# Setup-phase PSUM placement of the convolution tap transposes, with the waits around it, in a fused grouped-conv and adaptive FFN kernel

A Trainium2 kernel in raw Bass, reviewed for correctness before it was run.

## The reference

~~~python
import numpy as np
import jax
import jax.numpy as jnp
def _softmax(x, axis=-1):
    return jax.nn.softmax(x, axis=axis)
def _gelu(x):
    return jax.nn.gelu(x, approximate=True)
def _silu(x):
    return jax.nn.silu(x)
def _sigmoid(x):
    return jax.nn.sigmoid(x)
def _layernorm(x, axis=-1, eps=1e-05):
    m = jnp.mean(x, axis=axis, keepdims=True)
    v = jnp.var(x, axis=axis, keepdims=True)
    return (x - m) / jnp.sqrt(v + eps)
def _scatter_add(tgt, idx, src, axis=0):
    return tgt.at[idx].add(src)
def _segment_sum(src, seg, n):
    return jax.ops.segment_sum(src, seg, n)
kernel_name = 'mk_adaln_ffn_d1_seqx_r4_71960d'
def setup_inputs(seed: int=0):
    np.random.seed(seed)
    _w = jnp.asarray
    def _rec_inputs():
        import jax
        import jax.numpy as jnp
        _rk = jax.random.key(seed)
        x = -0.000125 + 0.9999 * jax.random.normal(jax.random.fold_in(_rk, 1), (64, 64, 1024), jnp.float32)
        _lenS = 64 - jax.random.randint(jax.random.fold_in(_rk, 7), (64,), 0, max(1, 64 // 4) + 1, jnp.int32)
        _lenS2 = 64 - jax.random.randint(jax.random.fold_in(_rk, 8), (64,), 0, max(1, 64 // 4) + 1, jnp.int32)
        cond_128 = 0.0061147 + 1.02565 * jax.random.normal(jax.random.fold_in(_rk, 11), (64, 128), jnp.float32)
        fside_S_0 = -0.022604 + 0.987366 * jax.random.normal(jax.random.fold_in(_rk, 12), (64,), jnp.float32)
        return (x, cond_128, fside_S_0)
    x, cond_128, fside_S_0 = _rec_inputs()
    def _L0_cond_setup():
        import jax, jax.numpy as jnp
        import numpy as np
        from jax import lax
        N, C_IN, L = (32, 64, 1024)
        C_OUT, K, GROUPS = (64, 9, 4)
        C_DIM, PAD, STRIDE = (128, 4, 1)
        key = jax.random.key(seed)
        k1, k2, k3, k4, k5 = jax.random.split(key, 5)
        x = jax.random.normal(k1, (N, C_IN, L), dtype=jnp.float32)
        c = jax.random.normal(k2, (N, C_DIM), dtype=jnp.float32)
        weight = jax.random.normal(k3, (C_OUT, C_IN // GROUPS, K), dtype=jnp.float32)
        c_weight = jax.random.normal(k4, (C_OUT, C_DIM), dtype=jnp.float32)
        bias = jax.random.normal(k5, (C_OUT,), dtype=jnp.float32)
        return {'x': x, 'c': c, 'weight': weight, 'c_weight': c_weight, 'bias': bias}
    _L0_cond_all = _L0_cond_setup()
    _L0_cond_in = {k: v for k, v in _L0_cond_all.items() if k in ('weight', 'c_weight')}
    del _L0_cond_all
    def _L0_ffn_setup():
        import jax, jax.numpy as jnp
        import numpy as np
        C_CLAMP = 0.5
        EPS = 1e-06
        key = jax.random.key(seed)
        ks = jax.random.split(key, 6)
        B_, S, D, O, R, E = (4, 512, 1024, 1024, 16, 8)
        x = jax.random.normal(ks[0], (B_, S, D), dtype=jnp.float32)
        W = jax.random.normal(ks[1], (O, D), dtype=jnp.float32) * (1.0 / np.sqrt(D))
        b = jax.random.normal(ks[2], (O,), dtype=jnp.float32) * 0.01
        A = jax.random.normal(ks[3], (E, D, R), dtype=jnp.float32) * (1.0 / np.sqrt(D))
        Bm = jax.random.normal(ks[4], (E, R, O), dtype=jnp.float32) * (1.0 / np.sqrt(R))
        p_scores = jax.random.uniform(ks[5], (E,), dtype=jnp.float32)
        return {'x': x, 'W': W, 'b': b, 'A': A, 'B': Bm, 'p_scores': p_scores}
    _L0_ffn_all = _L0_ffn_setup()
    _L0_ffn_in = {k: v for k, v in _L0_ffn_all.items() if k in ('W', 'b', 'A', 'B', 'p_scores')}
    del _L0_ffn_all
    return {'x': x, 'cond_128': cond_128, 'fside_S_0': fside_S_0, 'L0_cond_weight': _L0_cond_in['weight'], 'L0_cond_c_weight': _L0_cond_in['c_weight'], 'L0_ffn_W': _L0_ffn_in['W'], 'L0_ffn_b': _L0_ffn_in['b'], 'L0_ffn_A': _L0_ffn_in['A'], 'L0_ffn_B': _L0_ffn_in['B'], 'L0_ffn_p_scores': _L0_ffn_in['p_scores']}
def reference(x, cond_128, fside_S_0, L0_cond_weight, L0_cond_c_weight, L0_ffn_W, L0_ffn_b, L0_ffn_A, L0_ffn_B, L0_ffn_p_scores):
    import jax
    import jax.numpy as jnp
    def _L0_cond_ref(x, c, weight, c_weight, bias):
        import jax, jax.numpy as jnp
        import numpy as np
        from jax import lax
        N, C_IN, L = (32, 64, 1024)
        C_OUT, K, GROUPS = (64, 9, 4)
        C_DIM, PAD, STRIDE = (128, 4, 1)
        out = lax.conv_general_dilated(x, weight, window_strides=(STRIDE,), padding=[(PAD, PAD)], dimension_numbers=('NCH', 'OIH', 'NCH'), feature_group_count=GROUPS)
        ctx = jnp.einsum('nd,od->no', c, c_weight)
        out = out + ctx[:, :, None] + bias[None, :, None]
        return out
    def _L0_ffn_ref(x, W, b, A, B, p_scores):
        import jax, jax.numpy as jnp
        import numpy as np
        C_CLAMP = 0.5
        EPS = 1e-06
        z = jnp.einsum('bsd,od->bso', x, W) + b
        u = jnp.einsum('bsd,edr->ebsr', x, A)
        m = jnp.einsum('ebsr,ero,e->bso', u, B, p_scores)
        norm_z = jnp.linalg.norm(z, axis=-1, keepdims=True)
        norm_m = jnp.linalg.norm(m, axis=-1, keepdims=True)
        gamma = jnp.minimum(C_CLAMP * norm_z / (norm_m + EPS), 1.0)
        return z + gamma * m
    x = x + _L0_ffn_ref(_L0_cond_ref(x, cond_128, L0_cond_weight, L0_cond_c_weight, fside_S_0), L0_ffn_W, L0_ffn_b, L0_ffn_A, L0_ffn_B, L0_ffn_p_scores)
    return x
_drawn_inputs = setup_inputs
def setup_inputs(seed=0):
    import zlib
    import numpy as np
    out = dict(_drawn_inputs(seed))
    spreads = {}
    factors = {'L0_ffn_b': 64.0}
    for name, (base, spread) in spreads.items():
        noise = np.random.default_rng([zlib.crc32(name.encode()), seed]).standard_normal(out[name].shape)
        drawn = base * np.exp(spread * noise) if base else spread * noise
        out[name] = jnp.asarray(drawn.astype(out[name].dtype))
    for name, factor in factors.items():
        out[name] = (out[name] * factor).astype(out[name].dtype)
    return out
~~~

## The kernel before

This version failed with a data race:

~~~text
PsumBankConflict: PSUM bank conflict (core 0): Activation READ(side) and the earlier PE WRITE(side) both use PSUM bank 7, partitions 0-31, and nothing orders them: the earlier instruction is PE instruction #11 and engine Activation is only synchronized with PE instructions through #2. Two engines may not access one 2048-byte PSUM bank within the same 32-partition quadrant at the same time, reads included and whether or not their bytes overlap (here partitions 0-15 on PE and 0-127 on Activation): the bank is one single-ported RAM per partition and the hardware does not arbitrate. On trn2 the NEFF runs to completion and NRT reports TRAINIUM_NC_ERROR_TYPE_PSUM_COLLISION (NRT_EXEC_COMPLETED_WITH_ERR, code 1004), a colliding read can return corrupted data and a colliding Activation or DVE write is mostly dropped; measured for every pairing of a PE write, an Activation read or write and a DVE read or write in one block, clean across quadrants and across banks. Order the two with a semaphore wait, or put them on different banks. (neuron-cc's scheduler fences such pairs, in a pass concourse does not run; Tile serializes the accesses to each PSUM bank.)
Prior Instruction I-238 :  PE Matmult out=[dt.float32@side_set+256:[[512, 16], [1, 64]]] in=[dt.float32@ident_set:[[128, 64], [1, 64]], dt.float32@conv_nat_set:[[144, 64], [9, 16]]] start_tensor_calc=True stop_tensor_calc=True tile_size=(64, 32) tile_position=(0, 0)  update:S[small_turned]++1
[cut]
~~~

~~~python
from contextlib import ExitStack
import concourse.bass as bass
from concourse import mybir
F32 = mybir.dt.float32
F32R = mybir.dt.float32r
BF16 = mybir.dt.bfloat16
ALU = mybir.AluOpType
ACT = mybir.ActivationFunctionType
AX_X = mybir.AxisListType.X
P = 128
BANK = 512
C_CLAMP = 0.5
EPS = 1e-6
def build(nc, x, cond, bias, conv_w, cond_w, ffn_w, ffn_b, ffn_a, ffn_bm, p_scores, out):
    N, C, L = x.shape
    CO, CI, K = conv_w.shape
    G = C // CI
    OG = CO // G
    PAD = K // 2
    S = P // CI
    J = L // S
    D = cond.shape[1]
    O = ffn_w.shape[0]
    E, _, R = ffn_a.shape
    ER = E * R
    NB = 4
    W2 = NB * C // P
    NT = NB // W2
    STEPS = N // NB
    XP = L + 2 * PAD
    JE = J + 2
    OB = O // P
    H = O // BANK
    SLOTS = 2 * S + S - 1
    assert J == P and OG * S == P and ER == P and S == 2 * PAD and H == 2 and G == NB == 4
    x_tiles = x.rearrange("(t w n) c l -> (t w) (n c) l", w=W2, n=NT)
    out_tiles = out.rearrange("(t w n) c l -> (t w) (n c) l", w=W2, n=NT)
    with ExitStack() as ctx:
        def sb(name, shape, dt=F32):
            return ctx.enter_context(nc.sbuf_tensor(name, shape, dt))
        def sem(name):
            return ctx.enter_context(nc.semaphore(name))
        wt_hi, wt_lo = (sb(f"wt_{h}", [P, S, O], F32R) for h in ("hi", "lo"))
        a_hi, a_lo = (sb(f"a_{h}", [P, S, ER], F32R) for h in ("hi", "lo"))
        pb_hi, pb_lo = (sb(f"pb_{h}", [P, O], F32R) for h in ("hi", "lo"))
        toep_hi, toep_lo = (sb(f"toep_{h}", [P, G, 2, P], F32R) for h in ("hi", "lo"))
        row_add = sb("row_add", [P, G, N])
        b_rows = sb("b_rows", [P, O])
        x_in = sb("x_in", [P, W2, XP])
        x_keep = sb("x_keep", [P, 2, W2, L])
        xT = sb("xT", [P, NB * G, S, CI])
        xs_hi, xs_lo = (sb(f"xs_{h}", [P, G, NB, JE], F32R) for h in ("hi", "lo"))
        y = sb("y", [P, G, NB, J])
        yT_hi, yT_lo = (sb(f"yT_{h}", [P, 2, S, W2 * P], F32R) for h in ("hi", "lo"))
        u_hi, u_lo = (sb(f"u_{h}", [P, W2 * P], F32R) for h in ("hi", "lo"))
        zb = sb("zb", [P, W2, O])
        squares = sb("squares", [P, O], BF16)
        ident = sb("ident", [P, P])
        same_i = sb("same_i", [P, CI])
        same_ng = sb("same_ng", [P, P // CI])
        edge_l = sb("edge_l", [P, W2, S, CI])
        half = sb("half", [P, 2])
        ssq = sb("ssq", [P, W2, 2])
        norms = sb("norms", [P, W2, 2])
        den = sb("den", [P, W2])
        rden = sb("rden", [P, W2])
        gamma = sb("gamma", [P, W2])
        shifts = zb[0:CI, :, :].rearrange("p w c -> p (w c)")[:, 0:SLOTS * CO].rearrange(
            "p (m o) -> p m o", o=CO)
        conv_nat = sb("conv_nat", [CO, CI * K])
        cond_nat = sb("cond_nat", [N, D])
        cond_w_nat = sb("cond_w_nat", [CO, D])
        condT = sb("condT", [D, N + CO])
        cw_wide = y[:, 2, :, :].rearrange("p (g a) j -> p g (a j)", g=G).rearrange("p g (q o) -> p g q o", q=S)
        bias_wide = y[0:1, 3, :, :].rearrange("p (g a) j -> p g (a j)", g=G).rearrange(
            "p g (q o) -> p g q o", q=S)
        bias_nat = sb("bias_nat", [1, CO])
        ones = sb("ones", [1, N])
        p_col = sb("p_col", [P, 1])
        a_nat = sb("a_nat", [P, E, S * R])
        toep_nat = y[:, 0:2, :, :].rearrange("p c n j -> p c (n j)")
        w_slots = [x_keep[:, 1, 0, :], x_keep[:, 1, 1, :], zb[:, 0, :], zb[:, 1, :]]
        b_nat = sb("b_nat", [P, O])
        z_ps = ctx.enter_context(nc.psum_tensor("z_ps", [P, H, BANK], F32))
        m_ps = ctx.enter_context(nc.psum_tensor("m_ps", [P, H, BANK], F32))
        ring = [ctx.enter_context(nc.psum_tensor(f"ring{i}", [P, BANK], F32)) for i in range(3)]
        side = ctx.enter_context(nc.psum_tensor("side", [P, BANK], F32))
        w_banks = [z_ps[:, 0, :], z_ps[:, 1, :], m_ps[:, 0, :], m_ps[:, 1, :]]
        small_loaded, b_rows_loaded = sem("small_loaded"), sem("b_rows_loaded")
        a_loaded, b_loaded = sem("a_loaded"), sem("b_loaded")
        w_loaded = [sem(f"w_loaded{i}") for i in range(len(w_slots))]
        ident_zero, ident_ready, masks_ready = sem("ident_zero"), sem("ident_ready"), sem("masks_ready")
        consts_set, pads_zero = sem("consts_set"), sem("pads_zero")
        small_turned, small_copied = sem("small_turned"), sem("small_copied")
        shifts_ready, toep_loaded = sem("shifts_ready"), sem("toep_loaded")
        row_add_sum, toep_hi_ready, toep_ready = sem("row_add_sum"), sem("toep_hi_ready"), sem("toep_ready")
        w_turned, w_hi_ready, w_ready = sem("w_turned"), sem("w_hi_ready"), sem("w_ready")
        a_hi_ready, pb_scaled, pb_hi_ready, ab_ready = (
            sem(s) for s in ("a_hi_ready", "pb_scaled", "pb_hi_ready", "ab_ready"))
        t1_done, t2_done, edge_done, conv_done, t3_done = (
            sem(s) for s in ("t1_done", "t2_done", "edge_done", "conv_done", "t3_done"))
        u_done, z_done, m_done = sem("u_done"), sem("z_done"), sem("m_done")
        t1_copied, t2_hi, edge_hi, t3_hi, u_hi_ready = (
            sem(s) for s in ("t1_copied", "t2_hi", "edge_hi", "t3_hi", "u_hi_ready"))
        squared = sem("squared")
        edge_l_ready, t2_lo, edge_lo, conv_biased, t3_lo, u_lo_ready = (
            sem(s) for s in ("edge_l_ready", "t2_lo", "edge_lo", "conv_biased", "t3_lo", "u_lo_ready"))
        z_biased, gamma_steps, out_ready = sem("z_biased"), sem("gamma_steps"), sem("out_ready")
        z_free, m_free = sem("z_free"), sem("m_free")
        x_kept = sem("x_kept")
        x_added, norms_ready = sem("x_added"), sem("norms_ready")
        x_loaded = [sem(f"x_loaded{w}") for w in range(W2)]
        stored = [[sem(f"stored{s}{w}") for w in range(W2)] for s in range(2)]
        block = ctx.enter_context(nc.Block())
        def steps(engine, step):
            with engine.Fori(0, STEPS // 2 - 1) as pair:
                step(pair * 2 + 1, 1, pair + 1)
                step(pair * 2 + 2, 0, pair + 1)
            step(STEPS - 1, 1, STEPS // 2)
        @block.sync
        def _(sp):
            def load_x(tile, w):
                sp.dma_start(x_in[:, w, PAD:PAD + L],
                             x_tiles[bass.ds(tile, 1), :, :].rearrange("a p l -> (a p) l")
                             ).then_inc(x_loaded[w], 16)
            def snapped(value):
                return value if isinstance(value, int) else sp.snap(value)
            def load_w(ob):
                sp.dma_start(w_slots[ob % 4], ffn_w[ob * P:(ob + 1) * P, :]).then_inc(w_loaded[ob % 4], 16)
            for w in range(W2):
                sp.sem_inc(stored[1][w], 16)
            sp.dma_start(conv_nat[:, :], conv_w.rearrange("o i k -> o (i k)")).then_inc(small_loaded, 16)
            sp.dma_start(cond_nat[:, :], cond).then_inc(small_loaded, 16)
            sp.dma_start(cond_w_nat[:, :], cond_w).then_inc(small_loaded, 16)
            sp.dma_start(bias_nat[:, :], bias.rearrange("(a o) -> a o", a=1)).then_inc(small_loaded, 16)
            for e in range(E):
                sp.dma_start(p_col[e * R:(e + 1) * R, :],
                             p_scores[e:e + 1].rearrange("(a b) -> a b", a=1).partition_broadcast(R)
                             ).then_inc(small_loaded, 16)
            for w in range(W2):
                load_x(w, w)
            for ob in range(2):
                load_w(ob)
            sp.dma_start(a_nat[:, :, :], ffn_a.rearrange("e (j q) r -> j e (q r)", q=S)).then_inc(a_loaded, 16)
            sp.dma_start(b_nat[:, :], ffn_bm.rearrange("e r o -> (e r) o")).then_inc(b_loaded, 16)
            sp.dma_start(b_rows[:, :], ffn_b.rearrange("(a o) -> a o", a=1).partition_broadcast(P)
                         ).then_inc(b_rows_loaded, 16)
            sp.wait_ge(shifts_ready, 3)
            for s in range(S):
                for c in range(2):
                    m = 2 * S - 1 - S * c - s
                    sp.dma_start(toep_nat[s * CI:(s + 1) * CI, c, :],
                                 shifts[:, m:m + S, :].rearrange("i m o -> i (m o)")).then_inc(toep_loaded, 16)
            sp.wait_ge(toep_loaded, 16 * 2 * S)
            for ob in range(2, 4):
                load_w(ob)
            for ob in range(4, OB):
                sp.wait_ge(w_turned, 2 * (ob - 4) + 2)
                load_w(ob)
            def load_next(t):
                for w in range(W2):
                    tile, read, used = (snapped(v) for v in (W2 * t + W2 + w, 4 * t + 2 * w + 2, W2 * t + w + 1))
                    sp.wait_ge(t1_done, read)
                    sp.wait_ge(edge_l_ready, used)
                    sp.wait_ge(x_kept, used)
                    load_x(tile, w)
            def store(f, par, w):
                tile, whole = (snapped(v) for v in (W2 * f + w, W2 * f + w + 1))
                sp.wait_ge(out_ready, whole)
                sp.dma_start(out_tiles[bass.ds(tile, 1), :, :].rearrange("a p l -> (a p) l"),
                             x_keep[:, par, w, :]).then_inc(stored[par][w], 16)
            load_next(0)
            with sp.Fori(0, STEPS // 2 - 1) as pair:
                for par in (1, 0):
                    t = pair * 2 + (2 - par)
                    load_next(t)
                    for w in range(W2):
                        store(t - 1, 1 - par, w)
            for w in range(W2):
                store(STEPS - 2, 0, w)
            for w in range(W2):
                store(STEPS - 1, 1, w)
            for w in range(W2):
                sp.wait_ge(stored[0][w], 16 * (STEPS // 2))
                sp.wait_ge(stored[1][w], 16 * (STEPS // 2) + 16)
        @block.tensor
        def _(pe):
            def three(ps, pairs, first=True, last=True):
                for i, (lh, ll, rh, rl) in enumerate(pairs):
                    for k, (a, b) in enumerate(((lh, rh), (lh, rl), (ll, rh))):
                        mm = pe.matmul(ps, a, b, start=(first and i == 0 and k == 0),
                                       stop=(last and i == len(pairs) - 1 and k == 2))
                return mm
            def ring_free(use, t):
                kind, n = divmod((use - 3) % 16, 4)
                if use < 3:
                    if isinstance(t, int) and t == 0:
                        return
                    pe.wait_ge(t3_lo, 4 * t - 4 + n + 1)
                else:
                    pe.wait_ge((t1_copied, t2_lo, conv_biased, t3_lo)[kind], 4 * t + n + 1)
            def t1(t, k):
                w, half_s = divmod(k, 2)
                bank = ring[k % 3]
                if half_s == 0:
                    pe.wait_ge(x_loaded[w], 16 * t + 16)
                ring_free(k, t)
                for a in range(4):
                    s = 4 * half_s + a
                    tr = pe.transpose(bank[:, a * P:(a + 1) * P], x_in[:, w, s:s + S * (J - 1) + 1:S],
                                      ident[:, :])
                tr.then_inc(t1_done, 1)
            def t2(t, n):
                bank = ring[(4 + n) % 3]
                pe.wait_ge(t1_copied, 4 * t + 2 * (n // NT) + 2)
                ring_free(4 + n, t)
                for g in range(G):
                    tr = pe.transpose(bank[:, g * P:(g + 1) * P],
                                      xT[:, n * G + g, :, :].rearrange("p s i -> p (s i)"), ident[:, :])
                tr.then_inc(t2_done, 1)
            def edge(t):
                pe.wait_ge(edge_l_ready, W2 * t + W2)
                if not (isinstance(t, int) and t == 0):
                    pe.wait_ge(u_lo_ready, t)
                for w in range(W2):
                    mm = pe.matmul(side[:, 256 + 8 * w:256 + 8 * w + 8],
                                   edge_l[:, w, :, :].rearrange("p s i -> p (s i)"), same_ng[:, :],
                                   start=True, stop=True)
                mm.then_inc(edge_done, 1)
            def conv(t, g):
                bank = ring[(8 + g) % 3]
                if g == 0:
                    pe.wait_ge(t2_lo, 4 * t + 4)
                    pe.wait_ge(edge_lo, t + 1)
                ring_free(8 + g, t)
                three(bank[:, :].rearrange("p (n j) -> p n j", n=NB),
                      [(toep_hi[:, g, c, :], toep_lo[:, g, c, :],
                        xs_hi[:, g, :, c:c + J], xs_lo[:, g, :, c:c + J]) for c in range(2)]
                      ).then_inc(conv_done, 1)
            def t3(t, g):
                bank = ring[(12 + g) % 3]
                pe.wait_ge(conv_biased, 4 * t + g + 1)
                ring_free(12 + g, t)
                for n in range(NB):
                    tr = pe.transpose(bank[:, n * P:(n + 1) * P], y[:, g, n, :], ident[:, :])
                tr.then_inc(t3_done, 1)
            def u(f, par):
                pe.wait_ge(t3_lo, 4 * f + 4)
                pe.wait_ge(edge_lo, f + 1)
                three(side[:, 0:W2 * P],
                      [(a_hi[:, q, :], a_lo[:, q, :], yT_hi[:, par, q, :], yT_lo[:, par, q, :])
                       for q in range(S)]).then_inc(u_done, 1)
            def z(f, par, w, h, part):
                if part == 0:
                    pe.wait_ge(z_free, 4 * f + 2 * w + h + 1)
                rows, cols = slice(w * P, (w + 1) * P), slice(h * BANK, (h + 1) * BANK)
                mm = three(z_ps[:, h, :],
                           [(yT_hi[:, par, q, rows], yT_lo[:, par, q, rows],
                             wt_hi[:, q, cols], wt_lo[:, q, cols]) for q in (2 * part, 2 * part + 1)],
                           first=(part == 0), last=(part == 3))
                if part == 3:
                    mm.then_inc(z_done, 1)
            def m(f, w):
                if w == 0:
                    pe.wait_ge(u_lo_ready, f + 1)
                pe.wait_ge(m_free, W2 * f + w + 1)
                rows = slice(w * P, (w + 1) * P)
                for h in range(H):
                    cols = slice(h * BANK, (h + 1) * BANK)
                    mm = three(m_ps[:, h, :],
                               [(u_hi[:, rows], u_lo[:, rows], pb_hi[:, cols], pb_lo[:, cols])])
                mm.then_inc(m_done, 1)
            pe.wait_ge(ident_ready, 1)
            pe.wait_ge(small_loaded, 16 * (4 + E))
            pe.transpose(side[:, 0:N], cond_nat[:, :], ident[0:N, 0:N])
            pe.transpose(side[:, N:N + CO], cond_w_nat[:, :], ident[0:CO, 0:CO]).then_inc(small_turned, 1)
            taps = conv_nat[:, :].rearrange("o (i k) -> o k i", k=K)
            for slot in range(K):
                bank, at = (ring[0], slot) if slot < 8 else (side, 4)
                mm = pe.matmul(bank[0:CI, at * CO:(at + 1) * CO], taps[:, K - 1 - slot, :],
                               ident[0:CO, 0:CO], start=True, stop=True)
            mm.then_inc(small_turned, 1)
            pe.wait_ge(small_copied, 3)
            for g in range(G):
                pe.matmul(side[:, N * g:N * (g + 1)], cw_wide[:, g, :, :].rearrange("d q o -> d (q o)"),
                          condT[:, 0:N], start=True, stop=False)
                mm = pe.matmul(side[:, N * g:N * (g + 1)],
                               bias_wide[:, g, :, :].rearrange("d q o -> d (q o)"), ones[:, :],
                               start=False, stop=True)
            mm.then_inc(row_add_sum, 1)
            pe.wait_ge(shifts_ready, 2)
            pe.wait_ge(pads_zero, 1)
            for k in range(4):
                t1(0, k)
            for n in range(NB):
                t2(0, n)
            pe.wait_ge(masks_ready, 1)
            pe.wait_ge(shifts_ready, 3)
            edge(0)
            def turn_w(ob, h):
                k = 2 * ob + h
                if h == 0:
                    pe.wait_ge(w_loaded[ob % 4], 16 * (ob // 4 + 1))
                if k >= 4:
                    pe.wait_ge(w_ready, k - 3)
                for a in range(4):
                    q = 4 * h + a
                    tr = pe.transpose(w_banks[k % 4][:, a * P:(a + 1) * P],
                                      w_slots[ob % 4][:, q:q + S * (J - 1) + 1:S], ident[:, :])
                tr.then_inc(w_turned, 1)
            for ob in range(2):
                for h in range(2):
                    turn_w(ob, h)
            pe.wait_ge(toep_ready, 2)
            for g in range(G):
                conv(0, g)
                turn_w(2 + g // 2, g % 2)
            for g in range(G):
                t3(0, g)
                turn_w(4 + g // 2, g % 2)
            for ob in range(6, OB):
                for h in range(2):
                    turn_w(ob, h)
            pe.wait_ge(w_ready, 2 * OB)
            pe.wait_ge(ab_ready, 2)
            def step(t, par, turn):
                f, fp = t - 1, 1 - par
                t1(t, 0)
                t1(t, 1)
                u(f, fp)
                z(f, fp, 0, 0, 0)
                t1(t, 2)
                z(f, fp, 0, 0, 1)
                t1(t, 3)
                z(f, fp, 0, 0, 2)
                t2(t, 0)
                z(f, fp, 0, 0, 3)
                t2(t, 1)
                z(f, fp, 0, 1, 0)
                t2(t, 2)
                z(f, fp, 0, 1, 1)
                t2(t, 3)
                edge(t)
                z(f, fp, 0, 1, 2)
                z(f, fp, 0, 1, 3)
                conv(t, 0)
                m(f, 0)
                conv(t, 1)
                z(f, fp, 1, 0, 0)
                conv(t, 2)
                z(f, fp, 1, 0, 1)
                conv(t, 3)
                z(f, fp, 1, 0, 2)
                t3(t, 0)
                z(f, fp, 1, 0, 3)
                t3(t, 1)
                z(f, fp, 1, 1, 0)
                t3(t, 2)
                z(f, fp, 1, 1, 1)
                t3(t, 3)
                z(f, fp, 1, 1, 2)
                z(f, fp, 1, 1, 3)
                m(f, 1)
            steps(pe, step)
            u(STEPS - 1, 1)
            for w in range(W2):
                for h in range(H):
                    for part in range(4):
                        z(STEPS - 1, 1, w, h, part)
                m(STEPS - 1, w)
        @block.scalar
        def _(act):
            def copy(dst, src):
                return act.activation(dst, src, ACT.Copy)
            def t1_copy(t, k):
                act.wait_ge(t1_done, 4 * t + k + 1)
                w, half_s = divmod(k, 2)
                tile = xT[:, NT * G * w:NT * G * (w + 1), 4 * half_s:4 * half_s + 4, :]
                copy(tile.rearrange("p a s i -> p s a i"),
                     ring[k % 3][:, :].rearrange("p (s a i) -> p s a i", s=4, i=CI)).then_inc(t1_copied, 1)
            def t2_high(t, n):
                act.wait_ge(t2_done, 4 * t + n + 1)
                copy(xs_hi[:, :, n, 0:J],
                     ring[(4 + n) % 3][:, :].rearrange("p (g j) -> p g j", g=G)).then_inc(t2_hi, 1)
            def edge_high(t):
                act.wait_ge(edge_done, t + 1)
                copy(xs_hi[:, :, :, J].rearrange("p g n -> p n g"),
                     side[:, 256:272].rearrange("p (n g) -> p n g", n=NB)).then_inc(edge_hi, 1)
            def t3_high(t, par, g):
                act.wait_ge(t3_done, 4 * t + g + 1)
                yv = yT_hi[:, par, :, :].rearrange("p q (n g o) -> p g n q o", n=NB, g=G)
                copy(yv[:, g, :, :, :],
                     ring[(12 + g) % 3][:, :].rearrange("p (n q o) -> p n q o", n=NB, q=S)).then_inc(t3_hi, 1)
            def u_high(f):
                act.wait_ge(u_done, f + 1)
                copy(u_hi[:, :], side[:, 0:W2 * P]).then_inc(u_hi_ready, 1)
            def square_z(f, w):
                act.wait_ge(z_biased, 4 * f + 2 * w + 2)
                act.activation(squares[:, :], zb[:, w, :], ACT.Square,
                               accum_out=ssq[:, w, 0:1]).then_inc(squared, 1)
            def square_m(f, w):
                act.wait_ge(m_done, W2 * f + w + 1)
                act.activation(squares[:, :], m_ps[:, :, :].rearrange("p h c -> p (h c)"), ACT.Square,
                               accum_out=ssq[:, w, 1:2]).then_inc(squared, 1)
            act.wait_ge(small_turned, 1)
            copy(condT[:, :], side[0:D, 0:N + CO]).then_inc(small_copied, 1)
            act.wait_ge(row_add_sum, 1)
            copy(row_add[:, :, :], side[:, 0:G * N].rearrange("p (g n) -> p g n", g=G)).then_inc(shifts_ready, 1)
            for k in range(4):
                t1_copy(0, k)
            for n in range(NB):
                t2_high(0, n)
            edge_high(0)
            def w_high(k):
                ob, h = divmod(k, 2)
                act.wait_ge(w_turned, k + 1)
                copy(wt_hi[:, 4 * h:4 * h + 4, ob * P:(ob + 1) * P],
                     w_banks[k % 4].rearrange("p (q o) -> p q o", q=4)).then_inc(w_hi_ready, 1)
            act.wait_ge(toep_loaded, 16 * 2 * S)
            for c in range(2):
                copy(toep_hi[:, :, c, :].rearrange("p g (q o) -> p g q o", q=S),
                     toep_nat[:, c, :].rearrange("p (q g o) -> p g q o", q=S, g=G)).then_inc(toep_hi_ready, 1)
            for k in range(2 * OB - 4):
                if k >= 8:
                    t3_high(0, 0, k - 8)
                w_high(k)
            for k in range(2 * OB - 4, 2 * OB):
                w_high(k)
            act.wait_ge(a_loaded, 16)
            copy(a_hi[:, :, :].rearrange("p q (e r) -> p q e r", e=E),
                 a_nat[:, :, :].rearrange("p e (q r) -> p q e r", q=S)).then_inc(a_hi_ready, 1)
            act.wait_ge(pb_scaled, 1)
            copy(pb_hi[:, :], b_nat[:, :]).then_inc(pb_hi_ready, 1)
            def step(t, par, turn):
                f = t - 1
                t1_copy(t, 0)
                t1_copy(t, 1)
                u_high(f)
                t1_copy(t, 2)
                t1_copy(t, 3)
                for n in range(NB):
                    t2_high(t, n)
                edge_high(t)
                square_z(f, 0)
                square_m(f, 0)
                for g in range(G):
                    t3_high(t, par, g)
                square_z(f, 1)
                square_m(f, 1)
            steps(act, step)
            u_high(STEPS - 1)
            for w in range(W2):
                square_z(STEPS - 1, w)
                square_m(STEPS - 1, w)
        @block.vector
        def _(dve):
            def rest(dst, whole, high):
                return dve.tensor_tensor(dst, whole, high.bitcast(F32), ALU.subtract)
            def edge_left(t, w):
                if not (isinstance(t, int) and t == 0):
                    dve.wait_ge(edge_done, t)
                dve.wait_ge(x_loaded[w], 16 * t + 16)
                dve.tensor_tensor(edge_l[:, w, :, :],
                                  x_in[:, w, L:L + S].unsqueeze(2).to_broadcast([P, S, CI]),
                                  same_i[:, :].unsqueeze(1).to_broadcast([P, S, CI]),
                                  ALU.mult).then_inc(edge_l_ready, 1)
            def keep_x(t, par, w, stores):
                dve.wait_ge(x_loaded[w], 16 * t + 16)
                if stores is not None:
                    dve.wait_ge(stored[par][w], 16 * stores)
                dve.tensor_copy(x_keep[:, par, w, :], x_in[:, w, PAD:PAD + L]).then_inc(x_kept, 1)
            def t2_low(t, n):
                dve.wait_ge(t2_hi, 4 * t + n + 1)
                rest(xs_lo[:, :, n, 0:J], ring[(4 + n) % 3][:, :].rearrange("p (g j) -> p g j", g=G),
                     xs_hi[:, :, n, 0:J]).then_inc(t2_lo, 1)
            def edge_low(t):
                dve.wait_ge(edge_hi, t + 1)
                rest(xs_lo[:, :, :, J].rearrange("p g n -> p n g"),
                     side[:, 256:272].rearrange("p (n g) -> p n g", n=NB),
                     xs_hi[:, :, :, J].rearrange("p g n -> p n g")).then_inc(edge_lo, 1)
            def conv_bias(t, g):
                dve.wait_ge(conv_done, 4 * t + g + 1)
                dve.tensor_tensor(y[:, g, :, :],
                                  ring[(8 + g) % 3][:, :].rearrange("p (n j) -> p n j", n=NB),
                                  row_add[:, g, bass.ds(t * NB, NB)].unsqueeze(2).to_broadcast([P, NB, J]),
                                  ALU.add).then_inc(conv_biased, 1)
            def t3_low(t, par, g):
                dve.wait_ge(t3_hi, 4 * t + g + 1)
                lo, hi = (v[:, par, :, :].rearrange("p q (n g o) -> p g n q o", n=NB, g=G)[:, g, :, :, :]
                          for v in (yT_lo, yT_hi))
                rest(lo, ring[(12 + g) % 3][:, :].rearrange("p (n q o) -> p n q o", n=NB, q=S),
                     hi).then_inc(t3_lo, 1)
            def u_low(f):
                dve.wait_ge(u_hi_ready, f + 1)
                rest(u_lo[:, :], side[:, 0:W2 * P], u_hi[:, :]).then_inc(u_lo_ready, 1)
            def z_bias(f, w, h):
                dve.wait_ge(z_done, 4 * f + 2 * w + h + 1)
                cols = slice(h * BANK, (h + 1) * BANK)
                dve.tensor_tensor(zb[:, w, cols], z_ps[:, h, :], b_rows[:, cols],
                                  ALU.add).then_inc(z_biased, 1)
                dve.wait_ge(z_biased, 4 * f + 2 * w + h + 1)
                dve.sem_inc(z_free, 1)
            def finish(f, par, w):
                tile = W2 * f + w
                dve.wait_ge(norms_ready, tile + 1)
                dve.tensor_scalar(den[:, w:w + 1], norms[:, w, 1:2], EPS, 1 / C_CLAMP,
                                  ALU.add, ALU.mult).then_inc(gamma_steps, 1)
                dve.wait_ge(gamma_steps, 3 * tile + 1)
                dve.reciprocal(rden[:, w:w + 1], den[:, w:w + 1]).then_inc(gamma_steps, 1)
                dve.wait_ge(gamma_steps, 3 * tile + 2)
                dve.tensor_scalar(gamma[:, w:w + 1], norms[:, w, 0:1], rden[:, w:w + 1], 1.0,
                                  ALU.mult, ALU.min).then_inc(gamma_steps, 1)
                dve.wait_ge(gamma_steps, 3 * tile + 3)
                dve.wait_ge(x_added, tile + 1)
                dve.scalar_tensor_tensor(x_keep[:, par, w, :], m_ps[:, :, :].rearrange("p h c -> p (h c)"),
                                         gamma[:, w:w + 1], x_keep[:, par, w, :],
                                         ALU.mult, ALU.add).then_inc(out_ready, 1)
                dve.wait_ge(out_ready, tile + 1)
                dve.sem_inc(m_free, 1)
            dve.sem_inc(z_free, 2)
            dve.sem_inc(m_free, 1)
            dve.memset(x_in[:, :, 0:PAD], 0.0)
            dve.memset(x_in[:, :, PAD + L:XP], 0.0)
            dve.memset(half[:, :], 0.5)
            dve.memset(ones[:, :], 1.0).then_inc(pads_zero, 1)
            dve.memset(shifts[:, :, :], 0.0).then_inc(consts_set, 1)
            dve.wait_ge(ident_ready, 1)
            dve.tensor_reduce(same_i[:, :], ident[:, :].rearrange("p (a i) -> p i a", i=CI), AX_X, ALU.add)
            dve.tensor_reduce(same_ng[:, :], ident[:, :].rearrange("p (a i) -> p a i", i=CI), AX_X,
                              ALU.add).then_inc(masks_ready, 1)
            dve.wait_ge(small_loaded, 16 * (4 + E))
            dve.tensor_copy(bias_wide[:, :, :, :],
                            bias_nat[:, :].rearrange("a (g o) -> a g o", g=G).unsqueeze(2)
                            .to_broadcast([1, G, S, OG])).then_inc(small_copied, 1)
            dve.wait_ge(small_copied, 2)
            dve.tensor_copy(cw_wide[:, :, :, :],
                            condT[:, N:N + CO].rearrange("d (g o) -> d g o", g=G).unsqueeze(2)
                            .to_broadcast([D, G, S, OG])).then_inc(small_copied, 1)
            dve.wait_ge(small_turned, 2)
            dve.wait_ge(consts_set, 1)
            dve.tensor_copy(shifts[:, S - 1:2 * S - 1, :],
                            ring[0][0:CI, :].rearrange("p (s o) -> p s o", s=8)).then_inc(shifts_ready, 1)
            dve.tensor_copy(shifts[:, 2 * S - 1, :], side[0:CI, 4 * CO:5 * CO]).then_inc(shifts_ready, 1)
            dve.wait_ge(masks_ready, 1)
            for w in range(W2):
                edge_left(0, w)
                keep_x(0, 0, w, None)
            for n in range(NB):
                t2_low(0, n)
            edge_low(0)
            for c in range(2):
                dve.wait_ge(toep_hi_ready, c + 1)
                rest(toep_lo[:, :, c, :].rearrange("p g (q o) -> p g q o", q=S),
                     toep_nat[:, c, :].rearrange("p (q g o) -> p g q o", q=S, g=G),
                     toep_hi[:, :, c, :].rearrange("p g (q o) -> p g q o", q=S)).then_inc(toep_ready, 1)
            def w_low(k):
                ob, h = divmod(k, 2)
                dve.wait_ge(w_hi_ready, k + 1)
                dst = (slice(None), slice(4 * h, 4 * h + 4), slice(ob * P, (ob + 1) * P))
                rest(wt_lo[dst], w_banks[k % 4].rearrange("p (q o) -> p q o", q=4),
                     wt_hi[dst]).then_inc(w_ready, 1)
            for k in range(4):
                w_low(k)
            dve.wait_ge(toep_ready, 2)
            for g in range(G):
                conv_bias(0, g)
                w_low(4 + g)
            for g in range(G):
                t3_low(0, 0, g)
                w_low(8 + g)
            for k in range(12, 2 * OB):
                w_low(k)
            dve.wait_ge(a_hi_ready, 1)
            rest(a_lo[:, :, :].rearrange("p q (e r) -> p q e r", e=E),
                 a_nat[:, :, :].rearrange("p e (q r) -> p q e r", q=S),
                 a_hi[:, :, :].rearrange("p q (e r) -> p q e r", e=E)).then_inc(ab_ready, 1)
            dve.wait_ge(b_loaded, 16)
            dve.tensor_scalar(b_nat[:, :], b_nat[:, :], p_col[:, :], None, ALU.mult).then_inc(pb_scaled, 1)
            dve.wait_ge(pb_hi_ready, 1)
            rest(pb_lo[:, :], b_nat[:, :], pb_hi[:, :]).then_inc(ab_ready, 1)
            dve.wait_ge(b_rows_loaded, 16)
            def step(t, par, turn):
                f = t - 1
                edge_left(t, 0)
                keep_x(t, par, 0, turn)
                u_low(f)
                edge_left(t, 1)
                t2_low(t, 0)
                keep_x(t, par, 1, turn)
                z_bias(f, 0, 0)
                for n in range(1, NB):
                    t2_low(t, n)
                edge_low(t)
                z_bias(f, 0, 1)
                conv_bias(t, 0)
                conv_bias(t, 1)
                conv_bias(t, 2)
                finish(f, 1 - par, 0)
                conv_bias(t, 3)
                t3_low(t, par, 0)
                z_bias(f, 1, 0)
                for g in range(1, G):
                    t3_low(t, par, g)
                z_bias(f, 1, 1)
                finish(f, 1 - par, 1)
            steps(dve, step)
            u_low(STEPS - 1)
            for w in range(W2):
                for h in range(H):
                    z_bias(STEPS - 1, w, h)
                finish(STEPS - 1, 1, w)
        @block.gpsimd
        def _(pool):
            def add_x(f, par, w):
                pool.wait_ge(z_biased, 4 * f + 2 * w + 2)
                pool.tensor_tensor(x_keep[:, par, w, :], x_keep[:, par, w, :], zb[:, w, :],
                                   ALU.add).then_inc(x_added, 1)
            def roots(f, w):
                pool.wait_ge(squared, 4 * f + 2 * w + 2)
                pool.tensor_tensor(norms[:, w, :], ssq[:, w, :], half[:, :], ALU.pow).then_inc(norms_ready, 1)
            pool.memset(ident[:, :], 0.0).then_inc(ident_zero, 1)
            pool.wait_ge(ident_zero, 1)
            pool.affine_select(out=ident[:, :], in_=ident[:, :], compare_op=ALU.not_equal, fill=1.0, base=0,
                               pattern=[[-1, P]], channel_multiplier=1).then_inc(ident_ready, 1)
            pool.wait_ge(pads_zero, 1)
            with pool.Fori(0, STEPS // 2 - 1) as pair:
                for par in (1, 0):
                    t = pair * 2 + (2 - par)
                    for w in range(W2):
                        add_x(t - 1, 1 - par, w)
                        roots(t - 1, w)
            for f, par in ((STEPS - 2, 0), (STEPS - 1, 1)):
                for w in range(W2):
                    add_x(f, par, w)
                    roots(f, w)
_INS = ["x", "cond_128", "fside_S_0", "L0_cond_weight", "L0_cond_c_weight", "L0_ffn_W", "L0_ffn_b",
        "L0_ffn_A", "L0_ffn_B", "L0_ffn_p_scores"]
def kernel(**inputs):
    import numpy as np
    import concourse.bacc as bacc
    from concourse.bass_utils import run_bass_kernel_spmd
    nc = bacc.Bacc("TRN2", target_bir_lowering=False, num_devices=1)
    arrays, args = {}, []
    for name in _INS:
        a = np.ascontiguousarray(inputs[name])
        arrays[f"in_{name}"] = a
        args.append(nc.dram_tensor(f"in_{name}", a.shape, mybir.dt.from_np(a.dtype), kind="ExternalInput").ap())
    shape = inputs["x"].shape
    out = nc.dram_tensor("out", shape, F32, kind="ExternalOutput").ap()
    build(nc, *args, out)
    r = run_bass_kernel_spmd(nc, [arrays], core_ids=[0])
    return r.results[0]["out"]
~~~

## The change

The nine convolution taps are transposed on TensorE at start-up and copied into `shifts`, from which the Toeplitz weights are built. The ninth tap now goes to `ring[1]`, so before `edge(0)` `side` holds only the conditioning transposes and the row sums. TensorE waits for all three `shifts_ready` increments before its first ring transpose, so the start-up readers of the ring banks and of `side` have finished before those banks are reused.

~~~diff
--- before.py
+++ after.py
@@ -275,9 +275,9 @@
             pe.transpose(side[:, 0:N], cond_nat[:, :], ident[0:N, 0:N])
             pe.transpose(side[:, N:N + CO], cond_w_nat[:, :], ident[0:CO, 0:CO]).then_inc(small_turned, 1)
             taps = conv_nat[:, :].rearrange("o (i k) -> o k i", k=K)
             for slot in range(K):
-                bank, at = (ring[0], slot) if slot < 8 else (side, 4)
+                bank, at = ring[slot // 8], slot % 8
                 mm = pe.matmul(bank[0:CI, at * CO:(at + 1) * CO], taps[:, K - 1 - slot, :],
                                ident[0:CO, 0:CO], start=True, stop=True)
             mm.then_inc(small_turned, 1)
             pe.wait_ge(small_copied, 3)
@@ -287,16 +287,15 @@
                 mm = pe.matmul(side[:, N * g:N * (g + 1)],
                                bias_wide[:, g, :, :].rearrange("d q o -> d (q o)"), ones[:, :],
                                start=False, stop=True)
             mm.then_inc(row_add_sum, 1)
-            pe.wait_ge(shifts_ready, 2)
+            pe.wait_ge(shifts_ready, 3)
             pe.wait_ge(pads_zero, 1)
             for k in range(4):
                 t1(0, k)
             for n in range(NB):
                 t2(0, n)
             pe.wait_ge(masks_ready, 1)
-            pe.wait_ge(shifts_ready, 3)
             edge(0)
             def turn_w(ob, h):
                 k = 2 * ob + h
                 if h == 0:
@@ -539,9 +538,9 @@
             dve.wait_ge(small_turned, 2)
             dve.wait_ge(consts_set, 1)
             dve.tensor_copy(shifts[:, S - 1:2 * S - 1, :],
                             ring[0][0:CI, :].rearrange("p (s o) -> p s o", s=8)).then_inc(shifts_ready, 1)
-            dve.tensor_copy(shifts[:, 2 * S - 1, :], side[0:CI, 4 * CO:5 * CO]).then_inc(shifts_ready, 1)
+            dve.tensor_copy(shifts[:, 2 * S - 1, :], ring[1][0:CI, 0:CO]).then_inc(shifts_ready, 1)
             dve.wait_ge(masks_ready, 1)
             for w in range(W2):
                 edge_left(0, w)
                 keep_x(0, 0, w, None)
~~~

## The check

The check is the build for the chip, then a run in the instruction-level simulator with its race detector on. The run must end, and the outputs must be finite and agree with the reference within bounds. The ways it can end:

A. it passes
B. a data race: two accesses to the same memory (SBUF, PSUM or DRAM) that nothing orders, a PSUM bank conflict among them
C. a semaphore race: a wait that different increments can meet, or an increment or clear that is not ordered with a wait and can change what the wait sees
D. deadlock or hang: instructions wait on each other for ever, whether the build finds the cycle, the simulator stops, or the run times out
E. NaN or inf turns up in an output or on the way
F. wrong values: finite, but they differ from the reference by more than the check allows
G. a read of memory that was never written or still holds another tile's data, or an access out of bounds
H. the build refuses the kernel: no space, an operand or instruction that the hardware rules do not allow, or a check of the builder such as low-precision accumulation
I. the chip stops the program with an error

## The review, before the run

**The edited setup.** `side` receives two transposes, and ACT reads them after `small_turned` 1. PE writes `side` again only after `pe.wait_ge(small_copied, 3)`. That count is ACT's condT copy plus DVE's two wide copies, so all three are needed. No tap lands in `side` any more, which removes the reported conflict.

Taps 0–7 go to `ring[0]` and tap 8 to `ring[1]`. DVE reads both after `small_turned` 2. `shifts_ready` totals 3 (one ACT, two DVE). Both waiters, PE and SP, now ask for 3, so the sum is unambiguous. `t1(0, k)` and `edge(0)` start after those reads. Safe. No cycle: nothing that yields the three increments depends on later PE work.

**Aliases.** `shifts` lies in `zb`, and `load_w(2)` follows the full `toep_loaded` wait. `toep_nat` lies in `y`; `conv_bias(0, g)` follows `toep_ready` 2. `w_slots[0:2]` lie in `x_keep` parity 1, which is rewritten only in step 1, after every `w_low`. Safe.

**side in the loop.** `edge(t)` waits `u_lo_ready` t, and `u(f)` waits `edge_lo` f+1. Each covers the ACT and DVE readers. Safe.

**z_ps and m_ps.** `z_free` starts at 2 and `m_free` at 1, and each wait names the previous reader of the bank. ACT's `square_m` precedes DVE's `finish` through `squared` and `norms_ready`. Safe.

**SBUF reuse.** `xT`, `xs`, `y`, `yT` and `u` are rewritten only after a later PE completion. `x_keep` waits on `stored`; parity 1 carries the initial 16, and the final waits of 128 and 144 match eight stores each. Safe.

**Ring banks.** This place deserves the least trust. Sixteen uses per step go to `ring[use % 3]`, and the numbering restarts at 0 each step. Within a step, the user three places back had the same bank, so `(use - 3) % 16` is right. Across the step boundary it is not, because 16 is not a multiple of 3.

- Use 15 is `t3(t-1, 3)`: bank 15 % 3 = 0.
- Use 0 is `t1(t, 0)`: bank 0.
- `ring_free(0, t)` computes (0 − 3) % 16 = 13, so kind 3 and n = 1. It waits `t3_lo` ≥ 4t − 4 + 2, which covers use 13 in bank 1.
- Use 1 waits for use 14 and needs 13. Use 2 waits for 15 and needs 14. Both are covered.

So `t1(t, 0)` may overwrite `ring[0]` before ACT's `t3_high(t-1, par, 3)` and DVE's `t3_low(t-1, par, 3)` have read it.

Other waits do not close the gap. After `t3(t-1, 3)`, PE runs two z parts with no wait. It then runs `m(f, 1)`, whose `m_free` ≥ 2f + 2 is met by `finish(f, ·, 0)`. DVE issues that before `conv_bias(t-1, 3)` and before all `t3_low` calls of that step. `x_loaded[0]` traces only to early work of step t−1. The wait that would suffice, `pe.wait_ge(t3_lo, 4 * f + 4)` in `u`, comes after `t1(t, 0)` and `t1(t, 1)`.

At t = 1 the setup's `ab_ready` 2 covers everything. The first exposed trip is t = 2: the wait is `t3_lo` ≥ 6, and 8 is needed.

In time, the 18 matmuls between the two accesses probably let the readers finish, so values would likely be right. The earlier report, however, judges by established synchronisation ("only synchronized with PE instructions through #2"). The Trainium skill's PSUM page also says that a TensorE write and another engine's read in one bank and quadrant need ordering. A lenient detector that credits the semaphore's current value would miss this.

**Layout and numerics.** Tap index 8c + s − q, the edge column at J, the three-term float32r products and gamma all agree with the reference. The unused column 129 of `xs` is never read.

Chances: A 17%, B 74%, C 2%, D 2%, E 1%, F 1%, G 1%, H 1%, I 1%.

Forecast: B

## The result

The version failed with a data race.

~~~text
RaceCondition: Single-core race (core 0)
WRITE(squares) without proper synchronization with prior op WRITE(squares) which is Activation instruction #46, but this WRITE is only synchronized with Activation instructions through #45.
Prior Instruction I-1508 : ACT Activation wait:S[z_biased]>=R[Activation_tmp_1505] out=[dt.bfloat16@squares_set:[[1024, 128], [1, 1024]], dt.float32@ssq_set:[[4, 128], [1, 1]]] in=[dt.float32@zb_set:[[2048, 128], [1, 1024]], 0, 1, 0] func=ActivationFunctionType.Square  update:S[squared]++1
Current Instruction I-1514 : ACT Activation wait:S[m_done]>=R[Activation_tmp_1511] out=[dt.bfloat16@squares_set:[[1024, 128], [1, 1024]], dt.float32@ssq_set+1:[[4, 128], [1, 1]]] in=[dt.float32@m_ps_set:[[1024, 128], [1, 1024]], 0, 1, 0] func=ActivationFunctionType.Square  update:S[squared]++1
~~~

## The repair

A later version passed the same check. Against the failing version:

~~~diff
--- before.py
+++ after.py
@@ -192,13 +192,11 @@
                                        stop=(last and i == len(pairs) - 1 and k == 2))
                 return mm
             def ring_free(use, t):
-                kind, n = divmod((use - 3) % 16, 4)
-                if use < 3:
-                    if isinstance(t, int) and t == 0:
-                        return
-                    pe.wait_ge(t3_lo, 4 * t - 4 + n + 1)
-                else:
+                if use >= 3:
+                    kind, n = divmod(use - 3, 4)
                     pe.wait_ge((t1_copied, t2_lo, conv_biased, t3_lo)[kind], 4 * t + n + 1)
+                elif not (isinstance(t, int) and t == 0):
+                    pe.wait_ge(t3_lo, 4 * t - 4 + (4, 2, 3)[use])
             def t1(t, k):
                 w, half_s = divmod(k, 2)
                 bank = ring[k % 3]
@@ -398,6 +396,7 @@
                 act.activation(squares[:, :], zb[:, w, :], ACT.Square,
                                accum_out=ssq[:, w, 0:1]).then_inc(squared, 1)
             def square_m(f, w):
+                act.wait_ge(squared, 4 * f + 2 * w + 1)
                 act.wait_ge(m_done, W2 * f + w + 1)
                 act.activation(squares[:, :], m_ps[:, :, :].rearrange("p h c -> p (h c)"), ACT.Square,
                                accum_out=ssq[:, w, 1:2]).then_inc(squared, 1)
~~~

## Which parts matter

Each of these was run through the same check:

- only the part of the repair at lines 195 to 202 (from `kind, n = divmod((use - 3) % 16, 4)`) of the failing version: failed with a data race, as before
- only the part of the repair at lines 401 to 401 (from `act.wait_ge(m_done, W2 * f + w + 1)`) of the failing version: failed with a data race ("PsumBankConflict: PSUM bank conflict (core 0): Activation READ(ring0) and the earlier PE WRITE(ring0) both use PSUM bank 4, partitions 0-31, and nothing orders them: the earlier instruction is PE instruction #364 and engine Activation is only synchronized with PE instructions through #345. Two engines may not access one 2048-byte PSUM bank within the same 32-partition quadrant at the same time, reads included and whether or not their bytes overlap (here partitions 0-127 on PE and 0-127 on Activation): the bank is one single-ported RAM per partition and t")

## Why

The first stop is a write-after-write on the scratch tensor `squares`. Both `square_z` and `square_m` name `squares[:, :]` as the output of an ACT activation. `square_z` waits only on `z_biased`, and `square_m` only on `m_done`. Both increment `squared`, but the only waiter on that semaphore is `pool.wait_ge(squared, 4 * f + 2 * w + 2)` in `roots`. Nothing tells ACT, before it starts `square_m`, that its own `square_z` has finished.

**The count.** ACT setup issues 35 activations: condT, `row_add`, 4 `t1_copy`, 4 `t2_high`, 1 `edge_high`, 2 Toeplitz, 16 `w_high`, 4 `t3_high`, `a_hi` and `pb_hi`. Step t = 1 adds 4 `t1_copy`, 1 `u_high`, 4 `t2_high` and `edge_high`, which is #45. `square_z(0, 0)` is then #46, the prior write in the message. The `ssq_set+1` output of the current instruction gives w = 0, so it is `square_m(0, 0)`.

"Through #45" also fits. `edge_hi` releases DVE's `edge_low`, and `edge_lo` releases PE's `conv(1, 0)`. PE then issues `m(0, 0)`, whose `m_done` the current instruction waits on. That chain carries `edge_high` but not `square_z`. The opposite order, `square_m` before the next `square_z`, is covered: the later `z_bias` on DVE follows `finish`, which waits `norms_ready`, which waits `squared`.

**Repair, line 401.** `act.wait_ge(squared, 4 * f + 2 * w + 1)` counts two increments for each earlier tile plus this tile's `square_z`. Only that activation can complete the count, so the wait is exact and removes the race. The run with the `ring_free` part alone still failed as before, so this line is needed.

**Repair, `ring_free`.** This is a second, independent race that the first one hid. With line 401 alone the check stops on `ring0`: "PE instruction #364", with Activation synchronized only "through #345". PE setup issues 19 + 16 + 16 + 2 + 64 + 24 + 16 = 157 instructions. Following the step list, `t3(1, 3)` ends at 345, two z parts and `m(0, 1)` end at 363, and 364 is the first transpose of `t1(2, 0)`. So `t1(2, 0)` writes `ring[0]` while ACT's `t3_high` for g = 3 of the step before has not been ordered ahead of it.

The cause is `kind, n = divmod((use - 3) % 16, 4)`. Use 0 yields n = 1 and waits `t3_lo` for 4t − 2. The last user of bank 0 was use 15, which needs 4t. The repaired `4 * t - 4 + (4, 2, 3)[use]` gives 4t for use 0, 4t − 2 for use 1 (after use 13) and 4t − 1 for use 2 (after use 14). `t3_low` itself waits `t3_hi`, so both readers are covered. This cures the hazard. The branch for `use >= 3` yields the same numbers as before; only the cross-step wait matters.

The two parts together pass, and neither passes alone. The edit of the tap placement has nothing to do with either race: both pieces of code stood unchanged in the earlier version, which stopped in setup before reaching them. The `side` conflict is not reported again. No run shows whether the failing version's outputs would have matched the reference.

## On a chip

The reported race should do no harm to the result: no line of the code reads `squares`, and the two accumulators go to different columns of `ssq`, so the order of the scratch writes does not matter. The `ring[0]` race behind it is a real hazard: the Trainium skill's PSUM page says that a TensorE write overlapping a ScalarE read in one bank and quadrant raises error 1004 and mostly returns wrong data. Whether the two overlap on a chip depends on timing that nothing here shows.

## The review in hindsight

The letter is right, and the ring argument holds up exactly. The step "(0 − 3) % 16 = 13" against bank 15 % 3 = 0, with t = 2 as the first exposed trip, fits the instruction ids in the message of the run with line 401 alone.

The check stopped one step earlier, on a buffer the review never examined. Its reuse line reads "`xT`, `xs`, `y`, `yT` and `u` are rewritten only after a later PE completion", and `squares` is not in the list. `squared` is discussed only as a path to DVE: "ACT's `square_m` precedes DVE's `finish` through `squared` and `norms_ready`". ACT's own two activations were never compared with each other. The code shows it: both have `squares[:, :]` as output, they are adjacent in ACT's `step`, and no `act.wait_ge(squared, ...)` exists.

The guess that the 18 matmuls "probably let the readers finish" was unsupported. In the run with line 401 alone, the message calls PE's write the earlier access.

## What to carry to other kernels

List every on-chip buffer that is written, scratch outputs nobody reads included, and ask for each pair of overlapping writes, two on one engine included, what orders them; here the race detector did not take ACT's program order for an answer. When a rotating set of banks has a size that does not divide the uses per trip, compute the previous user across the trip boundary by bank number rather than by a fixed distance. Clearing an early race lets the check run on into code that the previous run never reached, so that code needs the same trace as the edited lines.
